# A change to a kernel

A Trainium2 kernel in raw Bass. Each change is traced through the code before it is run; then its result is given, and at the end why.

## The inputs

The reference program's inputs, by name, type and shape:

~~~text
L0_attn_x: float32 [4, 512, 512]
L0_attn_Wq: float32 [512, 16, 32]
L0_attn_bq: float32 [16, 32]
L0_attn_Wk: float32 [512, 16, 1]
L0_attn_bk: float32 [16, 1]
L0_attn_Wv: float32 [512, 16, 1]
L0_attn_bv: float32 [16, 1]
L0_ffn_weight: float32 [512, 512]
L0_ffn_bias: float32 [512]
L0_ffn_centroids: float32 [64, 512]
L0_ffn_assignments: int32 [512]
L0_c: float32 [4, 512]
L0_wmod: float32 [512, 3072]
L1_attn_w_q: float32 [512, 4096]
L1_attn_w_k: float32 [512, 1024]
L1_attn_w_v: float32 [512, 1024]
L1_attn_w_o: float32 [4096, 512]
L1_ffn_gate_wq: int32 [1792, 512]
L1_ffn_gate_scale: float32 [1792]
L1_ffn_up_wq: int32 [1792, 512]
L1_ffn_up_scale: float32 [1792]
L1_ffn_down_wq: int32 [512, 1792]
L1_ffn_down_scale: float32 [512]
L1_c: float32 [4, 512]
L1_wmod: float32 [512, 3072]
~~~

## The kernel

This version passes the check below. Parts that the changes do not touch are left out, as marked.

~~~python
from contextlib import ExitStack
import concourse.bass as bass
from concourse import mybir
ALU = mybir.AluOpType
ACT = mybir.ActivationFunctionType
AX = mybir.AxisListType
F32 = mybir.dt.float32
F32R = mybir.dt.float32r
BF16 = mybir.dt.bfloat16
I32 = mybir.dt.int32
P = 128
EPS = 1e-5
# ... lines 13 to 16 left out
MOD_SA, MOD_CA, MOD_GA, MOD_SB, MOD_CB, MOD_GB = range(6)
def adaln_two_blocks(nc, x, Wq, bq, Wk, bk, Wv, bv, ffn_w, ffn_b, cent, assign, c0, wmod0,
                     w_q, w_k, w_v, w_o, gate_wq, gate_s, up_wq, up_s, down_wq, down_s, c1, wmod1, out):
    B, S, D = x.shape
    DC = D // P
    TB = S // P
    NT = B * TB
# ... lines 24 to 26 left out
    HD = P
# ... lines 28 to 33 left out
    PAIR = 2
    assert D == 512 and S == 512 and E0 * H0 == D and GQ * HD == D and F % P == 0
    x_t = x.rearrange("b (t p) d -> b p t d", p=P)
    out_t = out.rearrange("b (t p) d -> b p t d", p=P)
    mid = nc.dram_tensor("x_mid", [B, S, D], F32, kind="Internal").ap()
    mid_t = mid.rearrange("b (t p) d -> b p t d", p=P)
    att = nc.dram_tensor("attended", [B, S, D], F32, kind="Internal").ap()
    att_t = att.rearrange("b (t p) d -> b p t d", p=P)
    ctx = ExitStack()
    with ctx:
# ... lines 44 to 47 left out
        def sem(name):
            names[0] += 1
            return ctx.enter_context(nc.semaphore(f"{name}_{names[0]}"))
# ... lines 51 to 56 left out
        rstd_2 = sb(ctx, "rstd_2", [P, NT], F32)
# ... lines 58 to 62 left out
        def mods_finish(link, layer, turned_mods, first, end, tmp):
            m = mod[layer]
            span = slice(DC * first, DC * end)
            link(nc.vector.tensor_copy(m[:, span, :], turned_mods.rearrange("p (n b) -> p n b", b=B)[:, span, :]))
            for which in range(first, end):
                v = m[:, DC * which:DC * which + DC, :]
                if which in (MOD_CA, MOD_CB):
                    link(nc.vector.tensor_scalar(v, v, 1.0, None, ALU.add))
                if which in (MOD_GA, MOD_GB):
                    link(nc.vector.tensor_scalar(tmp[:, 0], v, 0.0, 2.0, ALU.is_ge, ALU.mult))
                    link(nc.vector.tensor_scalar(tmp[:, 0], tmp[:, 0], 1.0, None, ALU.subtract))
# ... lines 74 to 83 left out
        def normalise(link, xt, mv, std, xh):
            link(nc.vector.reciprocal(std[:], std[:]))
            for t in range(TB):
                last = nc.vector.tensor_scalar(xh[:, t, :], xt[:, t, :], mv[:, t, 0:1], std[:, t:t + 1],
                                               ALU.subtract, ALU.mult)
# ... lines 89 to 93 left out
        def modulate(dst, bank, layer, scale, shift, c, b):
            return nc.scalar.activation(dst, ps[:, bank, :], ACT.Identity,
                                        bias=mod[layer][:, DC * shift + c, b:b + 1],
                                        scale=mod[layer][:, DC * scale + c, b:b + 1])
# ... lines 98 to 107 left out
        hA = [sb(second, f"hA{i}", [P, DC, PAIR * S], F32R) for i in range(2)]
# ... lines 109 to 131 left out
        with l0:
# ... lines 133 to 138 left out
            MODS = [(layer, v) for layer in range(2) for v in range(6)]
            MODS_EARLY = 8
            ld_wm = [sem(f"ld_wm{k}") for k in range(len(MODS) // 2)]
# ... lines 142 to 145 left out
            def make_mod(pe, m, banks, wm):
# ... lines 147 to 149 left out
                for k in range(DC):
                    last = nc.tensor.matmul(ps[0:B, banks + m % 2, :], cT[:, MODS[m][0], k, :], wm[:, k, :],
                                            start=(k == 0), stop=(k == DC - 1))
                last.then_inc(rows_full, 1)
            def copy_mod(act, m, banks):
                act.wait_ge(rows_full, m + 1)
                if m >= 2:
                    act.wait_ge(mods_ps, m - 1)
                nc.scalar.activation(mrow[:, m % 2, :], ps[0:B, banks + m % 2, :], ACT.Copy).then_inc(rows_copied, 1)
            def turn_mod(pe, m, turned):
                pe.wait_ge(rows_copied, m + 1)
                for c in range(DC):
                    k = (MODS[m][1] * DC + c) * B
# ... lines 163 to 165 left out
            with a:
# ... lines 167 to 177 left out
                hT = sb(a, "hT", [P, DC, S], F32)
# ... lines 179 to 187 left out
                var_done, std_done, xh_done, turned, hT_done = (sem(n) for n in ("var", "std", "xh", "turned", "hT"))
# ... lines 189 to 198 left out
                BANK_R, BANK_T, BANK_P, BANK_G = 0, 2, 6, 7
# ... lines 200 to 203 left out
                with nc.Block() as block:
                    @block.sync
                    def _(sp):
# ... lines 207 to 209 left out
                        def load_wm(dst, src, k, done):
                            cols = slice(2 * D * k, 2 * D * (k + 1))
                            sp.dma_start(dst, src.rearrange("(c p) n -> p c n", p=P)[:, :, cols]).then_inc(done, 16)
# ... lines 213 to 253 left out
                    def _(act):
# ... lines 255 to 261 left out
                        def transposed(b):
# ... lines 263 to 266 left out
                            for c in range(DC):
                                act.wait_ge(turned, DC * b + c + 1)
                                modulate(hT[:, c, :], BANK_T + c, 0, MOD_CA, MOD_SA, c, b).then_inc(hT_done, 1)
                        def copy_rows(m):
                            copy_mod(act, m, BANK_R)
# ... lines 272 to 291 left out
                    def _(dve):
                        n_chain = [0]
                        def link(ins):
                            n_chain[0] += 1
                            ins.then_inc(chain, 1)
                            dve.wait_ge(chain, n_chain[0])
# ... lines 298 to 320 left out
                        mods_finish(link, 0, turned_mods[0], MOD_SA, MOD_GA, tmp_g)
                        dve.sem_inc(mods_done, 1)
                        for b in range(B):
# ... lines 324 to 336 left out
                            nc.vector.tensor_tensor(s3, s3, wide(red[:, 0]), ALU.subtract).then_inc(logits, 1)
# ... lines 338 to 363 left out
                        dve.wait_ge(mods_ps, MODS_EARLY)
                        mods_finish(link, 0, turned_mods[0], MOD_SB, 6, tmp_g)
                        mods_finish(link, 1, turned_mods[1], MOD_SA, MOD_GA, tmp_g)
                    @block.tensor
                    def _(pe):
# ... lines 369 to 376 left out
                        def turn(b):
                            pe.wait_ge(xh_done, b + 1)
                            for c in range(DC):
                                if b >= 1:
                                    pe.wait_ge(hT_done, DC * (b - 1) + c + 1)
                                turn_chunk(BANK_T + c, xh, c).then_inc(turned, 1)
                        def make_rows(m):
                            layer, which = MODS[m]
                            wm = wm0[:, :, which * D:(which + 1) * D] if layer == 0 else wm1_b[:, :, which * D:(which + 1) * D]
                            make_mod(pe, m, BANK_R, wm)
                        def turn_rows(m):
                            turn_mod(pe, m, turned_mods[MODS[m][0]])
# ... lines 389 to 396 left out
                        for b in range(B):
                            if b == 0:
                                turn_rows(2)
                            pe.wait_ge(hT_done, DC * (b + 1))
                            if b >= 1:
                                pe.wait_ge(logits, b)
                            for t in range(TB):
                                for c in range(DC):
                                    last = nc.tensor.matmul(ps[:, BANK_P, t * 3 * E0:(t + 1) * 3 * E0],
                                                            hT[:, c, t * P:(t + 1) * P], wcat[:, c, :],
                                                            start=(c == 0), stop=(c == DC - 1))
                            last.then_inc(projected, 1)
                            if b + 1 < B:
                                turn(b + 1)
                            if b >= 1:
                                pe.wait_ge(gates_copied, b)
                            else:
                                make_rows(3)
                                pe.wait_ge(mods_done, 2)
                            gate_rows(pe, BANK_G, 0, MOD_GA, b).then_inc(gates_ps, 1)
                            for m in MODS_BEHIND[b]:
                                if m > 3:
                                    make_rows(m)
                            for m in MODS_BEHIND[b]:
                                turn_rows(m)
            f = ExitStack()
            with f:
                wT = [sb(f, f"wT{i}", [P, DC, D], F32R) for i in range(2)]
                cenT = sb(f, "cenT", [P, DC, NCL], F32)
                stats = sb(f, "stats", [P, NT, 6], F32)
                mv = sb(f, "mv", [P, TB, 2], F32)
                shift = sb(f, "shift", [P, NT], F32)
                std = sb(f, "std", [P, TB], F32)
                xh = sb(f, "xh", [P, TB, D], F32)
                hT = sb(f, "hT", [P, DC, S], F32)
                hP = [sb(f, f"hP{i}", [P, 2, DC, S], F32R) for i in range(2)]
                dense = sb(f, "dense", [P, NT, D], F32)
                wf = dense[:, NT - DC:, :]
                lg = sb(f, "lg", [P, TB, NCL], F32)
                pr = sb(f, "pr", [P, TB, NCL], F32)
                top = sb(f, "top", [P, TB, NCL], F32)
                red = sb(f, "red", [P, 3, TB], F32)
                qsel = sb(f, "qsel", [P, NT], F32)
                topc = sb(f, "topc", [P, NCL], F32)
                topv = sb(f, "topv", [NCL, 2], F32)
                ones = sb(f, "ones", [NCL, P], F32)
                selb = sb(f, "selb", [NCL, P], F32)
                clid = sb(f, "clid", [NCL, 1], I32)
                clidf = sb(f, "clidf", [NCL, 1], F32)
                onehot = asg[:].bitcast(F32)
                ROW_LO = 32
                with ExitStack() as early:
                    bias_hi = sb(early, "bias_hi", [ROW_LO + 1, D], F32R)
                rsel = sb(f, "rsel", [P, D], F32)
                bias_p = sb(f, "bias_p", [ROW_LO + 1, D], F32R)
                ones_p = sb(f, "ones_p", [ROW_LO + 1, P], F32R)
                gsel = sb(f, "gsel", [P, B, D], F32)
# ... lines 454 to 463 stand in the diff
                        for t in range(NT):
                            sp.wait_ge(s["x2"], t + 1)
                            sp.dma_start(mid_t[t // TB][:, t % TB, :], X[:, t, :]).then_inc(s["stored"], 16)
                        sp.wait_ge(s["stored"], 16 * NT)
                    @block.gpsimd
                    def _(pool):
                        nc.gpsimd.iota(clid[:], pattern=[[0, 1]], base=0, channel_multiplier=1).then_inc(s["iota"], 1)
                        nc.gpsimd.memset(bias_p[:].bitcast(F32), 0.0).then_inc(s["zeroed"], 1)
                        nc.gpsimd.memset(ones_p[:].bitcast(F32), 1.0).then_inc(s["zeroed"], 1)
                        nc.gpsimd.memset(ones[:], 1.0).then_inc(s["zeroed"], 1)
                        nc.gpsimd.memset(top[:], 0.0).then_inc(s["zeroed"], 1)
                        for c in range(DC):
                            pool.wait_ge(s["wf"], c + 1)
                            pool.wait_ge(s["w_hi"], c + 1)
                            nc.gpsimd.tensor_tensor(wT[1][:, c, :], wf[:, c, :], wT[0][:, c, :].bitcast(F32),
                                                    ALU.subtract).then_inc(s["w_lo"], 1)
# ... lines 480 to 485 stand in the diff
                            act.wait_ge(s["var"], b + 1)
                            nc.scalar.activation(std[:], mv[:, :, 1], ACT.Sqrt).then_inc(s["std"], 1)
                        def transposed(b):
                            if b >= 1:
                                act.wait_ge(s["lgps"], b)
                                act.wait_ge(s["lo"], DC * b)
                            if b >= 2:
                                act.wait_ge(s["dense"], TB * (b - 1))
                            for c in range(DC):
                                act.wait_ge(s["turned"], DC * b + c + 1)
                                modulate(hT[:, c, :], BANK_T + c, 0, MOD_CB, MOD_SB, c, b).then_inc(s["hT"], 1)
                                modulate(hP[0][:, b % 2, c, :], BANK_T + c, 0, MOD_CB, MOD_SB, c, b).then_inc(s["hi"], 1)
                        def drain(t):
                            act.wait_ge(s["dense"], t + 1)
                            if t >= NT - DC:
                                act.wait_ge(s["w_lo"], DC)
                            nc.scalar.activation(dense[:, t, :], ps[:, BANK_D + t % 2, :], ACT.Copy).then_inc(s["drained"], 1)
                        act.wait_ge(s["cen_ps"], 1)
                        nc.scalar.activation(cenT[:], ps[:, BANK_X, 0:DC * NCL].rearrange("p (c k) -> p c k", c=DC),
                                             ACT.Copy).then_inc(s["cenT"], 1)
                        for c in range(DC):
                            act.wait_ge(s["w_ps"], c + 1)
                            nc.scalar.activation(wf[:, c, :], ps[:, BANK_T + c, :], ACT.Copy).then_inc(s["wf"], 1)
                            nc.scalar.activation(wT[0][:, c, :], ps[:, BANK_T + c, :], ACT.Copy).then_inc(s["w_hi"], 1)
                            if c == 1:
                                root(0)
                        nc.scalar.activation(bias_hi[:], bias_r[0:ROW_LO + 1, :], ACT.Copy).then_inc(s["bias_hi"], 1)
                        act.wait_ge(s["zeroed"], 1)
                        nc.scalar.activation(bias_p[0:1, :], bias_r[0:1, :], ACT.Copy).then_inc(s["bias"], 1)
                        transposed(0)
                        for b in range(B):
                            if b + 1 < B:
                                root(b + 1)
                            act.wait_ge(s["lg"], b + 1)
                            nc.scalar.activation(lg[:], lg[:], ACT.Exp, scale=1.0 / TEMPERATURE).then_inc(s["ex"], 1)
                            for t in range(TB):
                                drain(TB * b + t)
                                if t == 1 and b + 1 < B:
                                    transposed(b + 1)
                        act.wait_ge(s["rsel_ps"], 1)
# ... lines 526 to 549 stand in the diff
                        def link(ins):
                            n_chain[0] += 1
                            ins.then_inc(s["chain"], 1)
                            dve.wait_ge(s["chain"], n_chain[0])
                        def statistics(b):
                            tile_stats(link, X[:, b * TB:(b + 1) * TB, :], stats, mv).then_inc(s["var"], 1)
                        def normal(b):
                            dve.wait_ge(s["std"], b + 1)
                            if b >= 1:
                                dve.wait_ge(s["turned"], DC * b)
                            normalise(link, X[:, b * TB:(b + 1) * TB, :], mv, std, xh).then_inc(s["xh"], 1)
                        statistics(0)
                        normal(0)
                        dve.wait_ge(s["iota"], 1)
                        link(nc.vector.tensor_copy(clidf[:], clid[:]))
                        link(nc.vector.tensor_scalar(onehot, asg[:], clidf[:, 0:1], None, ALU.is_equal))
                        dve.wait_ge(s["zeroed"], 4)
                        dve.wait_ge(s["bias_hi"], 1)
                        nc.vector.tensor_tensor(bias_p[ROW_LO:ROW_LO + 1, :], bias_r[ROW_LO:ROW_LO + 1, :],
                                                bias_hi[ROW_LO:ROW_LO + 1, :].bitcast(F32), ALU.subtract).then_inc(s["bias"], 1)
                        wide = lambda v: v.rearrange("p (k o) -> p k o", o=1).to_broadcast([P, TB, NCL])
                        for b in range(B):
                            for c in range(DC):
                                dve.wait_ge(s["hi"], DC * b + c + 1)
                                nc.vector.tensor_tensor(hP[1][:, b % 2, c, :], hT[:, c, :], hP[0][:, b % 2, c, :].bitcast(F32),
                                                        ALU.subtract).then_inc(s["lo"], 1)
                            if b + 1 < B:
                                dve.wait_ge(s["xh"], b + 1)
                                statistics(b + 1)
                            dve.wait_ge(s["lgps"], b + 1)
                            lp = ps[:, BANK_L, 0:TB * NCL].rearrange("p (t k) -> p t k", t=TB)
                            link(nc.vector.tensor_reduce(red[:, 0], lp, AX.X, ALU.max))
                            nc.vector.tensor_tensor(lg[:], lp, wide(red[:, 0]), ALU.subtract).then_inc(s["lg"], 1)
                            if b + 1 < B:
                                normal(b + 1)
                            dve.wait_ge(s["ex"], b + 1)
                            link(nc.vector.tensor_reduce(red[:, 1], lg[:], AX.X, ALU.add))
                            link(nc.vector.reciprocal(red[:, 1], red[:, 1]))
                            link(nc.vector.tensor_tensor(pr[:], lg[:], wide(red[:, 1]), ALU.mult))
                            link(nc.vector.tensor_reduce(red[:, 2], pr[:], AX.X, ALU.max))
                            link(nc.vector.tensor_scalar(qsel[:, b * TB:(b + 1) * TB], red[:, 2], THRESHOLD, None, ALU.is_gt))
                            link(nc.vector.tensor_tensor(top[:], top[:], pr[:], ALU.max))
                        nc.vector.tensor_reduce(topc[:], top[:].rearrange("p t k -> p k t"), AX.X, ALU.max).then_inc(s["top_done"], 1)
                        dve.wait_ge(s["top_ps"], 1)
                        link(nc.vector.tensor_reduce(topv[:, 0:1], ps[0:NCL, BANK_X, 0:P], AX.X, ALU.max))
                        link(nc.vector.tensor_scalar(topv[:, 1:2], topv[:, 0:1], THRESHOLD, None, ALU.is_gt))
                        nc.vector.tensor_scalar(selb[:], ones[:], topv[:, 1:2], None, ALU.mult).then_inc(s["selb"], 1)
                        dve.wait_ge(s["rsel"], 1)
                        dve.wait_ge(s["gate_ps"], B)
                        for b in range(B):
                            last = nc.vector.tensor_tensor(gsel[:, b, :], ps[:, BANK_T + b, :], rsel[:], ALU.mult)
                            last.then_inc(s["gsel"], 1)
                        def gated(b):
                            if b == 0:
                                dve.wait_ge(s["gsel"], B)
                            for t in range(TB * b, TB * (b + 1)):
                                dve.wait_ge(s["drained"], t + 1)
                                nc.vector.scalar_tensor_tensor(dense[:, t, :], dense[:, t, :], qsel[:, t:t + 1],
                                                               gsel[:, b, :], ALU.mult, ALU.mult).then_inc(s["u_done"], 1)
                        def statistics_2(b):
                            for t in range(TB * b, TB * (b + 1)):
                                dve.wait_ge(s["x2"], t + 1)
                                last = nc.vector.bn_stats(stats[:, t, :], X[:, t, :])
                            return last
                        def variances_2(first, end):
                            for t in range(first, end):
                                last = nc.vector.bn_aggr(mv_2[:, t, :], stats[:, t, :])
                            link(last)
                            nc.vector.tensor_scalar(mv_2[:, first:end, 1], mv_2[:, first:end, 1], EPS, None, ALU.add) \
                                .then_inc(s["var_2"], 1)
                        def inverse_2(i):
                            tiles = slice(TB * i, TB * (i + 1))
                            dve.wait_ge(s["std_2"], i + 1)
# ... lines 623 to 634 stand in the diff
                        variances_2(0, TB)
                        gated(2)
                        inverse_2(0)
# ... lines 638 to 650 stand in the diff
                            last = nc.tensor.transpose(ps[:, BANK_X, c * NCL:(c + 1) * NCL], cen_in[:, c * P:(c + 1) * P],
                                                       ident[0:NCL, 0:NCL])
                        last.then_inc(s["cen_ps"], 1)
                        for c in range(DC):
                            for o in range(DC):
                                last = nc.tensor.transpose(ps[:, BANK_T + c, o * P:(o + 1) * P],
                                                           w_in[:, o, c * P:(c + 1) * P], ident[:])
                            last.then_inc(s["w_ps"], 1)
                        def turn(b):
                            pe.wait_ge(s["xh"], b + 1)
                            for c in range(DC):
                                if b == 0:
                                    pe.wait_ge(s["w_hi"], c + 1)
                                else:
                                    pe.wait_ge(s["hi"], DC * (b - 1) + c + 1)
                                turn_chunk(BANK_T + c, xh, c).then_inc(s["turned"], 1)
                        def linear(t):
                            b, r = t // TB, t % TB
                            if t >= 2:
                                pe.wait_ge(s["drained"], t - 1)
                            if t == 0:
                                pe.wait_ge(s["w_lo"], DC)
                                pe.wait_ge(s["bias"], 2)
                            if r == 0:
                                pe.wait_ge(s["lo"], DC * (b + 1))
                            bank = ps[:, BANK_D + t % 2, :]
                            nc.tensor.matmul(bank, ones_p[:], bias_p[:], start=True, stop=False)
                            for c in range(DC):
                                for n, (i, k) in enumerate(((0, 0), (1, 0), (0, 1))):
                                    last = nc.tensor.matmul(bank, hP[i][:, b % 2, c, r * P:(r + 1) * P], wT[k][:, c, :],
                                                            start=False, stop=(c == DC - 1 and n == 2))
                            last.then_inc(s["dense"], 1)
                        turn(0)
                        for b in range(B):
                            if b == 0:
                                pe.wait_ge(s["cenT"], 1)
                            else:
                                pe.wait_ge(s["lg"], b)
                            pe.wait_ge(s["hT"], DC * (b + 1))
                            for t in range(TB):
                                for c in range(DC):
                                    last = nc.tensor.matmul(ps[:, BANK_L, t * NCL:(t + 1) * NCL],
                                                            hT[:, c, t * P:(t + 1) * P], cenT[:, c, :],
                                                            start=(c == 0), stop=(c == DC - 1))
                            last.then_inc(s["lgps"], 1)
                            linear(TB * b)
                            linear(TB * b + 1)
                            if b + 1 < B:
                                turn(b + 1)
                            else:
                                pe.wait_ge(s["hi"], DC * B)
                                for i in range(B):
                                    last = gate_rows(pe, BANK_T + i, 0, MOD_GB, i).then_inc(s["gate_ps"], 1)
                                pe.wait_ge(s["top_done"], 1)
                                nc.tensor.transpose(ps[0:NCL, BANK_X, 0:P], topc[:], ident[:]).then_inc(s["top_ps"], 1)
                            linear(TB * b + 2)
                            if b == B - 1:
                                pe.wait_ge(s["selb"], 1)
                                nc.tensor.matmul(ps[:, BANK_L, :], selb[:], onehot, start=True, stop=True).then_inc(s["rsel_ps"], 1)
                            linear(TB * b + 3)
                        pe.wait_ge(s["drained"], NT)
                        for m in range(MODS_EARLY, len(MODS)):
                            at_ = (m - MODS_EARLY) * D
                            make_mod(pe, m, BANK_D, wm1_a[:, :, at_:at_ + D])
                            if m > MODS_EARLY:
                                turn_mod(pe, m - 1, turned_late)
                        turn_mod(pe, len(MODS) - 1, turned_late)
                        pe.wait_ge(s["gsel"], B)
                        for i in range(PAIR):
# ... lines 720 to 726 stand in the diff
            NP = PAIR * TB
            UNITS = PAIR * GQ
            KEYS = [(i + 1) * P for i in range(TB)]
            SC = [(3, 0, 0), (2, 1, 0), (1, 2, 0), (0, 2, 256)]
            PO = {3: 0, 2: 512, 1: 896, 0: 1152}
            PW = 1280
            T0, T2, T1 = 0, 512, 768
            TW = 1152
            PVS = [(T0, 512, 0, 0), (T1, 384, P, 1), (T2, 256, 2 * P, 2)]
            BANK_S, BANK_T, BANK_V, BANK_J = 0, 3, 5, 6
            JOBS = ["V0", "K0", "Q0", "K1", "Q1", "V1"] + [f"Q{u}" for u in range(2, UNITS)] + \
                   [f"W{t}" for t in range(NP)]
            NJ = len(JOBS)
            TJOBS = ["V0"] + [f"0.{k}" for k in range(3)] + ["V1"] + [f"{u}.{k}" for u in range(1, UNITS) for k in range(3)]
            NTJ = len(TJOBS)
            TJOB = {n: i for i, n in enumerate(TJOBS)}
            assert NJ % 2 == 0 and NTJ % 2 == 0
            JOB = {n: i for i, n in enumerate(JOBS)}
            wq_in = sb(a, "wq_in", [P, DC, D], F32)
            wo_in = sb(a, "wo_in", [P, GQ, D], F32)
            wq = [sb(a, f"wq{i}", [P, DC, D], F32R) for i in range(2)]
            wk = [sb(a, f"wk{i}", [P, DC, HD], F32R) for i in range(2)]
            wv = [sb(a, f"wv{i}", [P, DC, HD], F32R) for i in range(2)]
            wo = [sb(a, f"wo{i}", [P, GQ, D], F32R) for i in range(2)]
            hT = hA
            acc = sb(a, "acc", [P, NP, D], F32)
            wq_v = w_q.rearrange("(c p) n -> p c n", p=P)
            wo_v = w_o.rearrange("(g h p) n -> g p h n", p=P, h=GQ)
            wo_ld = sem("wo_ld")
            qkv_split, wo_split = sem("qkv_split"), sem("wo_split")
            NSPL = 2 + GQ
            def load_q(sp, g):
                sp.dma_start(wq_in[:], wq_v[:, :, bass.ts(g, D)]).then_inc(q_in, 16)
            waits_seen = sem("waits_seen")
            def round_part(dst, src):
                nc.gpsimd.sem_inc(waits_seen, 1)
                return nc.gpsimd.tensor_copy(dst, src)
            def split_qkv(pool, hi_done, hi_base, before):
                n = 0
                for dst, src, w in ((wv, wv_in, HD), (wk, wk_in, HD), (wq, wq_in, D)):
                    for q in range(w // HD):
                        cols = slice(q * HD, (q + 1) * HD)
                        before(n)
                        round_part(dst[0][:, :, cols], src[:, :, cols]).then_inc(hi_done, 1)
                        n += 1
                        pool.wait_ge(hi_done, hi_base + n)
                        nc.gpsimd.tensor_tensor(dst[1][:, :, cols], src[:, :, cols], dst[0][:, :, cols].bitcast(F32),
                                                ALU.subtract).then_inc(qkv_split, 1)
            at = ExitStack()
            with at:
                with ExitStack() as early:
                    rows_1 = sb(early, "rows_1", [P, TB, D], F32)
                    hf = sb(early, "hf", [P, PAIR, DC, S], F32)
                kT = [sb(at, f"kT{i}", [P, PAIR, S], F32R) for i in range(2)]
                oT = [sb(at, f"oT{i}", [P, PAIR, GQ, S], F32R) for i in range(2)]
                vT = sb(at, "vT", [P, S], F32)
                V = [sb(at, f"V{i}", [P, PAIR, TB - 1, HD], F32R) for i in range(2)]
                qT = [sb(at, f"qT{i}", [P, 2, S - P], F32R) for i in range(2)]
# ... lines 785 to 811 left out
                BANK_G = (0, 1, 2, 5)
# ... lines 813 to 833 left out
                with nc.Block() as block:
# ... lines 835 to 849 left out
                    def _(pool):
# ... lines 851 to 864 left out
                        for pair in range(B // PAIR):
                            with pool.Fori(NKV * pair, NKV * (pair + 1)) as g:
                                pool.wait_ge(wo_ld, 16 * g + 16)
                                pool.wait_ge(job_full, NJ * g + 1)
                                for h in range(GQ):
                                    round_part(wo[0][:, h, :], wo_in[:, h, :]).then_inc(w_hi, 1)
                                    pool.wait_ge(w_hi, HIS * g + (NSPL + h + 1))
                                    nc.gpsimd.tensor_tensor(wo[1][:, h, :], wo_in[:, h, :], wo[0][:, h, :].bitcast(F32),
                                                            ALU.subtract).then_inc(wo_split, 1)
# ... lines 874 to 887 left out
                    def _(pe):
# ... lines 889 to 892 left out
                        for pair in range(B // PAIR):
# ... lines 894 to 909 left out
                            with pe.Fori(NKV * pair, NKV * (pair + 1)) as g:
# ... lines 911 to 914 left out
                                def project(name, w, cols, b):
                                    bank = job_bank(name)
                                    for c in range(DC):
                                        for n, (i, k) in enumerate(((0, 0), (0, 1), (1, 0))):
                                            last = nc.tensor.matmul(ps[:, bank, :], w[i][:, c, cols],
                                                                    hT[k][:, c, b * S:(b + 1) * S],
# ... lines 921 to 923 left out
                                def q_project(u):
                                    h = u % GQ
                                    project(f"Q{u}", wq, slice(h * HD, (h + 1) * HD), u // GQ)
                                def turn_bank(name):
                                    j = TJOB[name]
                                    pe.wait_ge(t_ready, NTJ * g + (j + 1))
                                    return BANK_T + j % 2
# ... lines 931 to 989 left out
                                project("V0", wv, slice(0, HD), 0)
                                split_done(2)
                                project("K0", wk, slice(0, HD), 0)
# ... lines 993 to 997 left out
                                project("K1", wk, slice(0, HD), 1)
# ... lines 999 to 1003 left out
                                project("V1", wv, slice(0, HD), 1)
# ... lines 1005 to 1024 left out
                    def _(act):
# ... lines 1026 to 1029 left out
                        tiles = slice(TB * PAIR, NT)
                        nc.scalar.activation(rstd_2[:, tiles], mv_2[:, tiles, 1], ACT.Sqrt).then_inc(std_late, 1)
# ... lines 1032 to 1034 left out
                        for pair in range(B // PAIR):
# ... lines 1036 to 1038 left out
                            for i in range(PAIR if pair >= 1 else 0):
                                for c in range(DC):
                                    act.wait_ge(n_turned, DC * (PAIR * (pair - 1) + i) + c + 1)
                                    modulate(hf[:, i, c, :], BANK_H[i][c], 1, MOD_CA, MOD_SA, c, PAIR * pair + i).then_inc(n_hf, 1)
                            with act.Fori(NKV * pair, NKV * (pair + 1)) as g:
                                def hi(name, dst, first, scale=1.0):
# ... lines 1045 to 1048 left out
                                    nc.scalar.activation(dst, bank[:, S - dst.shape[-1]:], ACT.Copy, scale=scale).then_inc(job_hi, 1)
# ... lines 1050 to 1061 left out
                                def turned_hi(name, dst, col, single=None, single_col=0):
                                    act.wait_ge(t_full, turned(g, name))
                                    bank = ps[:, BANK_T + TJOB[name] % 2, :]
# ... lines 1065 to 1106 left out
                        nc.scalar.activation(rstd_2[:, 0:1], rstd_2[:, 0:1], ACT.Sqrt)
# ... lines 1108 to 1110 left out
                    def _(dve):
# ... lines 1112 to 1115 left out
                        def link(ins):
                            n_chain[0] += 1
                            ins.then_inc(late_chain, 1)
                            dve.wait_ge(late_chain, n_chain[0])
# ... lines 1120 to 1122 left out
                        link(nc.vector.reciprocal(rstd_2[:, TB * PAIR:], rstd_2[:, TB * PAIR:]))
                        dve.wait_ge(masked, 2)
                        for pair in range(B // PAIR):
                            for i in range(PAIR if pair >= 1 else 0):
                                dve.wait_ge(ld_x[i], 16 * pair)
                                for t in range(TB):
                                    n = (PAIR * pair + i) * TB + t
                                    last = nc.vector.tensor_scalar(rows(i, t), rows(i, t), mv_2[:, n, 0:1], rstd_2[:, n:n + 1],
                                                                   ALU.subtract, ALU.mult)
                                last.then_inc(n_xh, 1)
                            for i in range(PAIR if pair >= 1 else 0):
                                for c in range(DC + 1):
                                    n = DC * (PAIR * (pair - 1) + i) + c
                                    if c < DC:
                                        dve.wait_ge(n_hf, n + 1)
                                        nc.vector.tensor_copy(hT[0][:, c, i * S:(i + 1) * S], hf[:, i, c, :]).then_inc(n_hi, 1)
                                    if c >= 1:
                                        dve.wait_ge(n_hi, n)
                                        nc.vector.tensor_tensor(hT[1][:, c - 1, i * S:(i + 1) * S], hf[:, i, c - 1, :],
                                                                hT[0][:, c - 1, i * S:(i + 1) * S].bitcast(F32),
                                                                ALU.subtract).then_inc(n_lo, 1)
                            with dve.Fori(NKV * pair, NKV * (pair + 1)) as g:
                                def lo(name, dst, hi_part, done, scale=1.0):
                                    j = JOB[name]
                                    dve.wait_ge(job_hi, NKQ * g + (KQ_JOBS.index(name) + 1))
                                    nc.vector.scalar_tensor_tensor(dst, ps[:, BANK_J + j % 2, S - dst.shape[-1]:], scale, hi_part.bitcast(F32),
                                                                   ALU.mult, ALU.subtract).then_inc(done, 1)
# ... lines 1150 to 1169 left out
                                def turned_lo(name, dst, hi_part, col):
                                    dve.wait_ge(t_hi, turned(g, name))
                                    nc.vector.tensor_tensor(dst, ps[:, BANK_T + TJOB[name] % 2, col:col + dst.shape[-1]],
                                                            hi_part.bitcast(F32), ALU.subtract).then_inc(t_ready, 1)
# ... lines 1174 to 1191 left out
                                for u in range(UNITS):
# ... lines 1193 to 1206 left out
                                    nc.vector.tensor_tensor(oT[1][:, u // GQ, u % GQ, :], ps[:, BANK_V, :],
                                                            oT[0][:, u // GQ, u % GQ, :].bitcast(F32), ALU.subtract) \
# ... lines 1209 to 1215 left out
        with f:
# ... lines 1217 to 1221 left out
            hd = [sb(f, f"hd{i}", [P, FC, S], F32R) for i in (1, 0)][::-1]
# ... lines 1223 to 1233 left out
            hT = [sb(f, f"hT{i}", [P, DC, S], F32R) for i in range(2)]
            sg = sb(f, "sg", [P, 2, S], F32)
            hid = sb(f, "hid", [P, 2, S], F32)
# ... lines 1237 to 1243 left out
            BANK_T, BANK_W = 4, 5
# ... lines 1245 to 1247 left out
            with nc.Block() as block:
# ... lines 1249 to 1287 left out
                def _(pool):
# ... lines 1289 to 1295 left out
                    add_attention(0, slice(1, 2))
# ... lines 1297 to 1299 left out
                def _(act):
# ... lines 1301 to 1306 left out
                    def modulated(r, b):
                        for c in range(DC):
# ... lines 1309 to 1312 left out
                            for dst, done in ((hf[:, c % 2, :], "hf"), (hT[0][:, c, :], "hi")):
                                nc.scalar.activation(dst, ps[:, BANK_T + c, :], ACT.Identity, bias=bias, scale=scale) \
                                    .then_inc(s[done], 1)
# ... lines 1316 to 1340 left out
                def _(dve):
# ... lines 1342 to 1352 left out
                    def normal(r, tiles, dst):
# ... lines 1354 to 1356 left out
                        for t in range(TB):
                            nc.vector.tensor_scalar(dst[:, t, :], tiles(t), mv[:, t, 0:1], std[:, t:t + 1],
                                                    ALU.subtract, ALU.mult).then_inc(s["xh"], 1)
                    def lows(r):
                        for c in range(DC):
                            dve.wait_ge(s["hi"], DC * r + (DC + c + 1))
                            nc.vector.tensor_tensor(hT[1][:, c, :], hf[:, c % 2, :], hT[0][:, c, :].bitcast(F32),
                                                    ALU.subtract).then_inc(s["lo"], 1)
# ... lines 1365 to 1373 left out
                    def batch(n, first, here, other):
                        for j in range(FC):
# ... lines 1376 to 1385 left out
                            nc.vector.tensor_tensor(hd[1][:, j, :], hid[:, j % 2, :], hd[0][:, j, :].bitcast(F32),
                                                    ALU.subtract).then_inc(s["hlo"], 1)
# ... lines 1388 to 1431 left out
                def _(pe):
                    def turn(r, src):
                        pe.wait_ge(s["xh"], TB * r + TB)
                        for c in range(DC):
                            pe.wait_ge(s["hi"], DC * r + (c + 1))
                            turn_chunk(BANK_T + c, src, c).then_inc(s["turned"], 1)
# ... lines 1438 to 1454 left out
                    def batch(n, first):
                        for j in range(FC):
# ... lines 1457 to 1465 left out
                            for w, bank, done in ((gw, 2 * (j % 2), "gate"), (uw, 2 * (j % 2) + 1, "up")):
                                for c in range(DC):
                                    for h in range(2):
                                        last = nc.tensor.matmul(ps[:, bank, :], w[:, c, j * P:(j + 1) * P], hT[h][:, c, :],
                                                                start=(c == 0 and h == 0), stop=(c == DC - 1 and h == 1))
                                last.then_inc(s[done], 1)
# ... lines 1472 to 1512 left out
~~~

## The check

Each version is built for the chip and then run in the instruction-level simulator with its race detector on. The run must end, and the outputs must be finite and agree with the reference within bounds. A version can fail by a data race, a semaphore race, a deadlock, NaN or inf, wrong values, a read of memory that it has not written, or a refusal by the build. The simulator fills memory that was never written with NaN and refuses most reads of bytes that still belong to an earlier tile.

## Change 1, to the kernel above

~~~diff
--- before.py
+++ after.py
@@ -454,10 +454,13 @@
                 names_ = ("chain", "var", "std", "xh", "turned", "hT", "hi", "lo", "cen_ps", "cenT", "w_ps", "wf", "w_hi",
                           "w_lo", "lgps", "lg", "ex", "iota", "zeroed", "bias_hi", "bias", "top_done", "top_ps", "selb", "rsel_ps",
                           "rsel", "gate_ps", "gsel", "dense", "drained", "u_done", "x2", "stored",
-                          "var_2", "std_2", "rstd_2", "xh_2", "turned_2", "hf_2", "hi_2", "lo_2")
+                          "var_2", "std_2", "rstd_2", "xh_2", "turned_2", "hf_2", "hi_2", "lo_2", "lo_first")
                 s = {n: sem("f_" + n) for n in names_}
                 BANK_L, BANK_X = 0, 1
                 BANK_T, BANK_D = 2, 6
+                def low_2(ops, i, c, done):
+                    cols = slice(i * S, (i + 1) * S)
+                    ops.tensor_tensor(hA[1][:, c, cols], hT[:, c, :], hA[0][:, c, cols].bitcast(F32), ALU.subtract).then_inc(done, 1)
                 with nc.Block() as block:
                     @block.sync
                     def _(sp):
@@ -480,6 +483,9 @@
                         for t in range(NT):
                             pool.wait_ge(s["u_done"], t + 1)
                             nc.gpsimd.tensor_tensor(X[:, t, :], X[:, t, :], dense[:, t, :], ALU.add).then_inc(s["x2"], 1)
+                        for c in range(DC):
+                            pool.wait_ge(s["hi_2"], c + 1)
+                            low_2(nc.gpsimd, 0, c, s["lo_first"])
                     @block.scalar
                     def _(act):
                         def root(b):
@@ -526,24 +532,32 @@
                         nc.scalar.activation(rsel[:], ps[:, BANK_L, :], ACT.Copy).then_inc(s["rsel"], 1)
                         copy_mod(act, MODS_EARLY, BANK_D)
                         copy_mod(act, MODS_EARLY + 1, BANK_D)
-                        for i in range(PAIR):
+                        def root_2(i):
                             tiles = slice(TB * i, TB * (i + 1))
                             act.wait_ge(s["var_2"], i + 1)
                             nc.scalar.activation(rstd_2[:, tiles], mv_2[:, tiles, 1], ACT.Sqrt).then_inc(s["std_2"], 1)
+                        def normal_2(i):
                             act.wait_ge(s["rstd_2"], i + 1)
+                            if i >= 1:
+                                act.wait_ge(s["turned_2"], DC * i)
                             for t in range(TB * i, TB * (i + 1)):
                                 last = nc.scalar.activation(xh[:, t % TB, :], X[:, t, :], ACT.Identity, bias=shift[:, t:t + 1],
                                                             scale=rstd_2[:, t:t + 1])
                             last.then_inc(s["xh_2"], 1)
-                            if i == 0:
-                                for m in range(MODS_EARLY + 2, len(MODS)):
-                                    copy_mod(act, m, BANK_D)
+                        def modulated_2(i):
                             for c in range(DC):
                                 act.wait_ge(s["turned_2"], DC * i + c + 1)
-                                if i == 1:
-                                    act.wait_ge(s["lo_2"], c + 1)
+                                if i >= 1:
+                                    act.wait_ge(s["lo_first"], c + 1)
                                 modulate(hT[:, c, :], BANK_T + c, 1, MOD_CA, MOD_SA, c, i).then_inc(s["hf_2"], 1)
-                                modulate(hA[0][:, c, i * S:(i + 1) * S], BANK_T + c, 1, MOD_CA, MOD_SA, c, i).then_inc(s["hi_2"], 1)
+                        root_2(0)
+                        normal_2(0)
+                        for m in range(MODS_EARLY + 2, len(MODS)):
+                            copy_mod(act, m, BANK_D)
+                        root_2(1)
+                        modulated_2(0)
+                        normal_2(1)
+                        modulated_2(1)
                     @block.vector
                     def _(dve):
                         n_chain = [0]
@@ -623,12 +637,9 @@
                             link(nc.vector.reciprocal(rstd_2[:, tiles], rstd_2[:, tiles]))
                             nc.vector.scalar_tensor_tensor(shift[:, tiles], mv_2[:, tiles, 0], -1.0, rstd_2[:, tiles],
                                                            ALU.mult, ALU.mult).then_inc(s["rstd_2"], 1)
-                        def lows_2(i):
-                            for c in range(DC):
-                                dve.wait_ge(s["hi_2"], DC * i + c + 1)
-                                nc.vector.tensor_tensor(hA[1][:, c, i * S:(i + 1) * S], hT[:, c, :],
-                                                        hA[0][:, c, i * S:(i + 1) * S].bitcast(F32), ALU.subtract) \
-                                    .then_inc(s["lo_2"], 1)
+                        def high_2(i, c):
+                            dve.wait_ge(s["hf_2"], DC * i + c + 1)
+                            nc.vector.tensor_copy(hA[0][:, c, i * S:(i + 1) * S], hT[:, c, :]).then_inc(s["hi_2"], 1)
                         gated(0)
                         gated(1)
                         link(statistics_2(0))
@@ -638,13 +649,18 @@
                         link(statistics_2(1))
                         variances_2(TB, 2 * TB)
                         gated(3)
-                        lows_2(0)
                         inverse_2(1)
-                        for b in range(PAIR, B):
-                            last = statistics_2(b)
-                        link(last)
-                        lows_2(1)
+                        statistics_2(2)
+                        for c in range(DC):
+                            high_2(0, c)
+                        link(statistics_2(3))
                         variances_2(TB * PAIR, NT)
+                        for c in range(DC + 1):
+                            if c < DC:
+                                high_2(1, c)
+                            if c >= 1:
+                                dve.wait_ge(s["hi_2"], DC + c)
+                                low_2(nc.vector, 1, c - 1, s["lo_2"])
                     @block.tensor
                     def _(pe):
                         for c in range(DC):
@@ -720,7 +736,7 @@
                             pe.wait_ge(s["xh_2"], i + 1)
                             for c in range(DC):
                                 if i >= 1:
-                                    pe.wait_ge(s["hi_2"], c + 1)
+                                    pe.wait_ge(s["hf_2"], c + 1)
                                 turn_chunk(BANK_T + c, xh, c).then_inc(s["turned_2"], 1)
         a = ExitStack()
         with a:
~~~

### Trace

**Step 1. The hunks.**
- Names: a new semaphore `lo_first`, and a helper `low_2(ops, i, c, done)` that writes `hA[1][:, c, cols]` from `hT[:, c, :]` and `hA[0][:, c, cols]`.
- Pool: after the `x2` loop, four waits on `hi_2`, each followed by a subtraction that increments `lo_first`.
- Scalar: the `PAIR` loop becomes `root_2`, `normal_2` and `modulated_2`. The order is root 0, normal 0, mod copies 10 and 11, root 1, modulated 0, normal 1, modulated 1. The write of `hA[0]` is gone. The wait on `lo_2` becomes `lo_first`, and a wait on `turned_2` is added.
- Vector: `lows_2` goes; `high_2` copies `hT` to `hA[0]` after `hf_2` and increments `hi_2`. `inverse_2(1)` moves earlier, statistics are split, and a pipelined tail handles i = 1.
- Tensor: the second turn waits on `hf_2` instead of `hi_2`.

**Step 2. Names and sizes.** No buffer grows. DC = 4, TB = 4, PAIR = 2; `gated(3)` puts B at least at 4, so with B = 4, NT = 16. `low_2` is defined before the block, after `hT`, and `hA` comes from `second`. For i = 1, `cols` is 512:1024 of a 1024-wide `hA`, matching `hT[:, c, :]` of 512. One semaphore is added to the 256 on the core, of which some are reserved. The printed lists are below that, though the full count is not shown.

**Step 3. Operand legality.** The Pool subtraction has all three operands in SBUF, so the ban on PSUM for that engine is not touched. Its F32R output from F32 inputs has the form of the Pool's write of `wT[1]`. The Vector copy from F32 `hT` into F32R `hA[0]` is the form used at `nc.vector.tensor_copy(hT[0][:, c, ...], hf[:, i, c, :])`. All operands start at partition 0, so the Vector engine's rule about two inputs in different quadrants is met.

**Step 4. Does the split still give the right values?** Formerly both parts came from the same bank through `modulate`. Now hi is the F32R copy of `hT`, and lo is `hT` minus that hi. Their sum is still `hT`, and every chunk gets both: i = 0 from `high_2(0, c)` and the Pool, i = 1 from `high_2(1, c)` and the Vector tail, whose `c - 1` runs 0 to 3. Nothing is left unwritten.

**Step 5. `hT` between the two passes.** Could the Scalar overwrite chunk c while a reader is active? Readers of pass 0 are the Vector copy and the Pool subtraction. The Pool waits `hi_2 >= c + 1`, met only when copy c has completed, then subtracts and raises `lo_first` to c + 1.
The Scalar waits `lo_first >= c + 1` before `modulate` with i = 1. For c = 0 the value is 1, for c = 3 it is 4. That one wait covers the Pool directly and the Vector copy through the Pool.

**Step 6. The Pool's reading of `hi_2`.** Only the Vector engine increments `hi_2`: 1 to 4 for pass 0, 5 to 8 for pass 1. A Pool wait for c + 1 at most 4 can be met only by pass-0 copies, since they come first on an in-order queue. The Pool reads columns 0:512 of `hA[0]`; pass 1 writes 512:1024.

**Step 7. The Vector tail.** At c = 0 it issues `high_2(1, 0)` after `hf_2 >= 5`. At c = 1 it issues copy 1, then waits `hi_2 >= 5` and subtracts chunk 0. At c = 4 only `hi_2 >= 8` and chunk 3 remain. Each subtraction is therefore behind a semaphore for its own copy, which the DRAIN warning for same-engine read-after-write requires.

**Step 8. PSUM banks 2 to 5.** Is dropping the second Scalar reader matched by the Tensor wait? The only reader of bank `BANK_T + c` in this phase is now `modulate(hT...)`, signalled by `hf_2`. The Tensor waits `hf_2 >= c + 1` before transposing i = 1 into it. The Vector copy reads SBUF. No two engines use one of these banks unordered here.

**Step 9. `xh`.** `normal_2(1)` overwrites all four slots. It waits `turned_2 >= 4`, all pass-0 transposes, so the reads are finished. The Tensor's second turn waits `xh_2 >= 2`.

**Step 10. Deadlock, followed round the engines.**
- Scalar `root_2(1)` needs `var_2 >= 2`, from `variances_2(TB, 2 * TB)` on the Vector queue, ahead of `inverse_2(1)`.
- Vector `inverse_2(1)` needs `std_2 >= 2`. `root_2(1)` stands after mod copies 10 and 11, which need only the Tensor rows and the Tensor's `turn_mod` transposes of earlier rows (`mods_ps`); the Tensor does those before waiting on `xh_2`. Some lines of `make_mod` are not printed, but its order against `copy_mod` is unchanged.
- `normal_2(1)` needs `rstd_2 >= 2`, from `inverse_2(1)`, which now precedes `high_2(0, ·)` and needs no `hf_2`.
- `statistics_2(2)` needs `x2` 12 and `statistics_2(3)` needs `x2` 16. The Pool finishes all 16 adds before its first `hi_2` wait, and `gated(3)` is already issued.
- `modulated_2(1)` needs `lo_first`, hence `hi_2` 1 to 4, hence `hf_2` 1 to 4 from `modulated_2(0)`, issued earlier.
The graph has no cycle.

**Step 11. Statistics.** `statistics_2(2)` is not linked, and the copies stand between it and `link(statistics_2(3))`. The Vector queue is strict FIFO, and the linked instruction is the last `bn_stats`; the same cover already serves four `bn_stats` per link. `variances_2(8, 16)` then reads slots 8 to 15, all written. `mv_2[:, 0:8]`, used earlier, is not touched.

**Step 12. Earlier contents.** Could `hA` be written earlier than before, over something still in use? `high_2(0, c)` follows `hf_2`, which follows mod copies 10 and 11 on the Scalar; the former Scalar write sat at the same point. The Pool write follows that. No write moves ahead of that point.

**Step 13. The block's end.** The last Vector instruction is now `low_2(nc.vector, 1, 3, ...)`, with no waiter inside the block; formerly a `link` in `variances_2` followed the lows. The next block's `project` reads `hT[k]` with k = 1, which is this data. Whether the end of `nc.Block()` drains the engines is not printed. The old block ended on an unwaited `tensor_scalar` into `mv_2`, read by the Scalar in the next block; whether a left-out line waits there is not shown. This stays the one open point, and nothing printed turns it into a failure. The Pool's last subtraction is waited on by the Scalar (`lo_first >= 4`).

**Step 14. Weighing.** No printed line shows a race, a cycle or an unwritten read. The riskiest new access is the Pool's read of `hT` against the Scalar's second write, closed by `act.wait_ge(s["lo_first"], c + 1)`. The residual risk is a race on the last lows across the block boundary. The forecast is that the version passes.

Verdict before the run: it passes the check (chance of passing: 87 in 100).

### Result

The version passed the check.

## Why change 1 passed

A near version failed with a semaphore race:

~~~text
SemaphoreRace: DVE (I-1282) increments semaphore 187:f_lo_2_158 from 4 to 5 and is not ordered after Activation (I-982)'s wait for it >= 2, which can be met by Pool (I-804) (incremented it to 2) and also by this update: on hardware the wait may pass after either.
~~~

From that version to this one (the hunks that bear on the fault; 2 others are left out):

~~~diff
--- before.py
+++ after.py
@@ -455,13 +455,11 @@
                           "w_lo", "lgps", "lg", "ex", "iota", "zeroed", "bias_hi", "bias", "top_done", "top_ps", "selb", "rsel_ps",
                           "rsel", "gate_ps", "gsel", "dense", "drained", "u_done", "x2", "stored",
-                          "var_2", "std_2", "rstd_2", "xh_2", "turned_2", "hf_2", "hi_2", "lo_2")
+                          "var_2", "std_2", "rstd_2", "xh_2", "turned_2", "hf_2", "hi_2", "lo_2", "lo_first")
                 s = {n: sem("f_" + n) for n in names_}
                 BANK_L, BANK_X = 0, 1
                 BANK_T, BANK_D = 2, 6
-                def lows_2(engine, ops, i):
-                    for c in range(DC):
-                        engine.wait_ge(s["hi_2"], DC * i + c + 1)
-                        ops.tensor_tensor(hA[1][:, c, i * S:(i + 1) * S], hT[:, c, :],
-                                          hA[0][:, c, i * S:(i + 1) * S].bitcast(F32), ALU.subtract).then_inc(s["lo_2"], 1)
+                def low_2(ops, i, c, done):
+                    cols = slice(i * S, (i + 1) * S)
+                    ops.tensor_tensor(hA[1][:, c, cols], hT[:, c, :], hA[0][:, c, cols].bitcast(F32), ALU.subtract).then_inc(done, 1)
                 with nc.Block() as block:
                     @block.sync
@@ -486,5 +484,7 @@
                             pool.wait_ge(s["u_done"], t + 1)
                             nc.gpsimd.tensor_tensor(X[:, t, :], X[:, t, :], dense[:, t, :], ALU.add).then_inc(s["x2"], 1)
-                        lows_2(pool, nc.gpsimd, 0)
+                        for c in range(DC):
+                            pool.wait_ge(s["hi_2"], c + 1)
+                            low_2(nc.gpsimd, 0, c, s["lo_first"])
                     @block.scalar
                     def _(act):
@@ -533,22 +533,30 @@
                         copy_mod(act, MODS_EARLY, BANK_D)
                         copy_mod(act, MODS_EARLY + 1, BANK_D)
-                        for i in range(PAIR):
+                        def root_2(i):
                             tiles = slice(TB * i, TB * (i + 1))
                             act.wait_ge(s["var_2"], i + 1)
                             nc.scalar.activation(rstd_2[:, tiles], mv_2[:, tiles, 1], ACT.Sqrt).then_inc(s["std_2"], 1)
+                        def normal_2(i):
                             act.wait_ge(s["rstd_2"], i + 1)
+                            if i >= 1:
+                                act.wait_ge(s["turned_2"], DC * i)
                             for t in range(TB * i, TB * (i + 1)):
                                 last = nc.scalar.activation(xh[:, t % TB, :], X[:, t, :], ACT.Identity, bias=shift[:, t:t + 1],
                                                             scale=rstd_2[:, t:t + 1])
                             last.then_inc(s["xh_2"], 1)
-                            if i == 0:
-                                for m in range(MODS_EARLY + 2, len(MODS)):
-                                    copy_mod(act, m, BANK_D)
+                        def modulated_2(i):
                             for c in range(DC):
                                 act.wait_ge(s["turned_2"], DC * i + c + 1)
-                                if i == 1:
-                                    act.wait_ge(s["lo_2"], c + 1)
+                                if i >= 1:
+                                    act.wait_ge(s["lo_first"], c + 1)
                                 modulate(hT[:, c, :], BANK_T + c, 1, MOD_CA, MOD_SA, c, i).then_inc(s["hf_2"], 1)
-                                modulate(hA[0][:, c, i * S:(i + 1) * S], BANK_T + c, 1, MOD_CA, MOD_SA, c, i).then_inc(s["hi_2"], 1)
+                        root_2(0)
+                        normal_2(0)
+                        for m in range(MODS_EARLY + 2, len(MODS)):
+                            copy_mod(act, m, BANK_D)
+                        root_2(1)
+                        modulated_2(0)
+                        normal_2(1)
+                        modulated_2(1)
                     @block.vector
                     def _(dve):
@@ -640,9 +651,15 @@
                         gated(3)
                         inverse_2(1)
-                        for b in range(PAIR, B):
-                            last = statistics_2(b)
-                        link(last)
-                        lows_2(dve, nc.vector, 1)
+                        statistics_2(2)
+                        for c in range(DC):
+                            high_2(0, c)
+                        link(statistics_2(3))
                         variances_2(TB * PAIR, NT)
+                        for c in range(DC + 1):
+                            if c < DC:
+                                high_2(1, c)
+                            if c >= 1:
+                                dve.wait_ge(s["hi_2"], DC + c)
+                                low_2(nc.vector, 1, c - 1, s["lo_2"])
                     @block.tensor
                     def _(pe):
~~~

The easiest place to break is the Scalar's second write of `hT`, while the Pool may still be reading pass 0's chunk. It is kept right by `act.wait_ge(s["lo_first"], c + 1)` on a semaphore that only the Pool's `low_2(nc.gpsimd, 0, c, s["lo_first"])` increments. A count of c + 1 can therefore mean only that Pool chunks 0 to c are done. The Vector engine's pass-1 subtractions go to `lo_2`, on which no printed line waits.

In the near version both engines incremented `lo_2`: `lows_2(pool, nc.gpsimd, 0)` and `lows_2(dve, nc.vector, 1)`. The Scalar's pass-1 write for c = 0 needed only `lo_2` at 1, and its `hi_2` increment then let the Vector engine subtract and increment `lo_2`. With the Pool's second subtraction still running, 1 + 1 meets the wait for 2, and `hT[:, 1, :]` could be overwritten under the Pool. The message names this pair: DVE's increment, Activation's wait for 2, and Pool as the other way to meet it. That overwrite itself is not run.

The rule comes from the message: an update that can meet a wait for an intermediate count, but that the wait does not count, must be ordered after that wait, or after the increments that the wait counts, if another engine's update can meet it too. In the kernel before the change only the Vector engine incremented `lo_2`, in order.

The trace in hindsight. The forecast was right. Step 5 decided it: it followed `lo_first` from the Pool's subtraction to the Scalar's overwrite of `hT`, and step 14 named that wait as the closing line. Step 5 took the Pool as the only source of `lo_first` without saying so; the code bears it out, and step 6 did make that check for `hi_2`. Step 13 rested on left-out lines and left the last Vector subtractions open across the block's end; the pass shows that the checker finds no race there, and settles nothing about the chip. Step 10 also leaned on unprinted lines of `make_mod`.

To carry over. When a change moves part of a loop's work to a second engine, check whether both engines now increment one semaphore that a third waits on at intermediate counts; the later engine's increments must be ordered after those waits, or after the increments that the waits count, or go to another semaphore.
